# A change to a kernel

A Trainium2 kernel in raw Bass. Each change is traced through the code before it is run; then its result is given, and at the end why.

## The inputs

From the reference program:

~~~python
kernel_name = 'mk_adj_resnorm_d2_adj_r2_981c21'
_drawn_inputs = setup_inputs
def setup_inputs(seed: int=0):
    np.random.seed(seed)
    _w = jnp.asarray
    def _rec_inputs():
        import jax
        import jax.numpy as jnp
        _gk = jax.random.key(seed)
        x = -0.0002928 + 1 * jax.random.normal(jax.random.fold_in(_gk, 1), (4096, 256), jnp.float32)
        _a = jax.random.bernoulli(jax.random.fold_in(_gk, 2), 0.00195312, (4096, 4096))
        _a = jnp.logical_or(_a, jnp.eye(4096, dtype=bool))
        _af = _a.astype(jnp.float32)
        _af = _af * jax.random.uniform(jax.random.fold_in(_gk, 3), (4096, 4096), jnp.float32, 0.05, 1)
        adj = _af
        return (x, adj)
    x, adj = _rec_inputs()
    def _L0_gnn_setup():
        import jax, jax.numpy as jnp
        import numpy as np
        N_NODES = 4096
        DIM = 256
        key = jax.random.key(seed)
        k1, k2, k3, k4 = jax.random.split(key, 4)
        x = jax.random.normal(k1, (N_NODES, DIM), dtype=jnp.float32)
        adj = jax.random.uniform(k2, (N_NODES, N_NODES), dtype=jnp.float32)
        bound = 1.0 / np.sqrt(DIM)
        W = jax.random.uniform(k3, (DIM, DIM), minval=-bound, maxval=bound, dtype=jnp.float32)
        b = jax.random.uniform(k4, (DIM,), minval=-bound, maxval=bound, dtype=jnp.float32)
        return {'x': x, 'adj': adj, 'W': W, 'b': b}
    _L0_gnn_all = _L0_gnn_setup()
    _L0_gnn_in = {k: v for k, v in _L0_gnn_all.items() if k in ('W', 'b')}
    del _L0_gnn_all
    def _L1_gnn_setup():
        import jax, jax.numpy as jnp
        import numpy as np
        N = 4096
        D = 256
        key = jax.random.key(seed)
        ks = jax.random.split(key, 6)
        s = 1.0 / np.sqrt(D)
        return {'x': jax.random.normal(ks[0], (N, D), jnp.float32), 'spatial_encoding': jax.random.normal(ks[1], (N, N), jnp.float32), 'edge_encoding': jax.random.normal(ks[2], (N, N), jnp.float32), 'Wq': jax.random.normal(ks[3], (D, D), jnp.float32) * s, 'bq': jnp.zeros((D,), jnp.float32), 'Wk': jax.random.normal(ks[4], (D, D), jnp.float32) * s, 'bk': jnp.zeros((D,), jnp.float32), 'Wv': jax.random.normal(ks[5], (D, D), jnp.float32) * s, 'bv': jnp.zeros((D,), jnp.float32)}
    _L1_gnn_all = _L1_gnn_setup()
    _L1_gnn_in = {k: v for k, v in _L1_gnn_all.items() if k in ('Wq', 'bq', 'Wk', 'bk', 'Wv', 'bv')}
    del _L1_gnn_all
    return {'x': x, 'adj': adj, 'L0_gnn_W': _L0_gnn_in['W'], 'L0_gnn_b': _L0_gnn_in['b'], 'L1_gnn_Wq': _L1_gnn_in['Wq'], 'L1_gnn_bq': _L1_gnn_in['bq'], 'L1_gnn_Wk': _L1_gnn_in['Wk'], 'L1_gnn_bk': _L1_gnn_in['bk'], 'L1_gnn_Wv': _L1_gnn_in['Wv'], 'L1_gnn_bv': _L1_gnn_in['bv']}
def setup_inputs(seed=0):
    import zlib
    import numpy as np
    out = dict(_drawn_inputs(seed))
    spreads = {'L1_gnn_bq': (0.0, 0.8), 'L1_gnn_bk': (0.0, 0.8), 'L1_gnn_bv': (0.0, 0.1)}
    factors = {}
    for name, (base, spread) in spreads.items():
        noise = np.random.default_rng([zlib.crc32(name.encode()), seed]).standard_normal(out[name].shape)
        drawn = base * np.exp(spread * noise) if base else spread * noise
        out[name] = jnp.asarray(drawn.astype(out[name].dtype))
    for name, factor in factors.items():
        out[name] = (out[name] * factor).astype(out[name].dtype)
    return out
~~~

## The kernel

This version passes the check below. Parts that the changes do not touch are left out, as marked.

~~~python
import concourse.bass as bass
from concourse import mybir
from contextlib import ExitStack
N, D, P = 4096, 256, 128
TILES = N // P
HALVES = D // P
BANK = 512
GROUPS = N // BANK
GT = BANK // P
# ... lines 10 to 16 stand in the diff
NEWTON_STEPS = 3
F32 = mybir.dt.float32
F32R = mybir.dt.float32r
# ... lines 20 to 22 left out
AX_X = mybir.AxisListType.X
def two_layers(nc, xT, x, adjT, adj, w0T, wqT, wkT, wvT, b0, bq, bk, bv, eye, out):
    q_dram = nc.dram_tensor("q_scratch", (TILES, P, 2, HALVES, P), F32, kind="Internal").ap()
    x1_dram = nc.dram_tensor("x1_scratch", (TILES, P, D), F32, kind="Internal").ap()
# ... lines 27 to 50 stand in the diff
        for n in shape[1:]:
            words *= n
# ... lines 53 to 65 stand in the diff
    stats = little("stats", [P, 6])
    mean_var = little("mean_var", [P, 2])
# ... lines 68 to 77 stand in the diff
        def psum(name):
# ... lines 79 to 87 stand in the diff
        w0_ready = sem("w0_ready")
        wq_scaled = sem("wq_scaled")
        w_hi = sem("w_hi")
# ... lines 91 to 97 left out
        a_loaded = [sem(f"a_loaded{i}") for i in range(AC)]
# ... lines 99 to 101 left out
        agg_read = sem("agg_read")
        agg_biased = sem("agg_biased")
        x_loaded = [sem(f"x_loaded{i}") for i in range(2)]
        x_added = sem("x_added")
        x1_ready = sem("x1_ready")
        x1b_ready = sem("x1b_ready")
        x1_stored = [sem(f"x1_stored{i}") for i in range(2)]
        x1b_stored = [sem(f"x1b_stored{i}") for i in range(2)]
# ... lines 110 to 114 left out
        qkv_product = sem("qkv_product")
        qkv_hi = sem("qkv_hi")
# ... lines 117 to 130 stand in the diff
        sum_found = sem("sum_found")
        sum_inverted = sem("sum_inverted")
        o_half = sem("o_half")
        o_read = sem("o_read")
# ... lines 135 to 142 left out
        held = {name: sem(f"held_{name}") for name in ("vector", "gpsimd")}
        def hold(engine, name, semaphore, value):
# ... lines 145 to 153 stand in the diff
                sp.dma_start(x0_raw[:, slot], xT[2 * i + slot]).then_inc(x0_loaded[slot], 16)
            load_x0(0, 0, False)
            load_x0(0, 1, False)
            for n, w in enumerate((wqT, wkT, wvT)):
                sp.dma_start(w_raw[:, n + 1], w).then_inc(w_loaded, 16)
            sp.dma_start(b0_all[:, :], b0.partition_broadcast(P)).then_inc(const_loaded, 16)
            sp.dma_start(bv_all[:, :], bv.partition_broadcast(P)).then_inc(const_loaded, 16)
            sp.dma_start(bq_raw[:, :], bq).then_inc(const_loaded, 16)
            sp.dma_start(bk_col[:, :], bk).then_inc(const_loaded, 16)
            sp.dma_start(ident[:, :], eye).then_inc(const_loaded, 16)
            for c in range(AC):
                sp.dma_start(a_raw[:, c], adjT[0][:, c]).then_inc(a_loaded[c], 16)
# ... lines 166 to 175 left out
            with sp.Fori(1, TILES // 2) as i:
                for slot in range(2):
                    load_a(2 * i + slot)
                    sp.wait_ge(x_added, 2 * i + slot - 1)
                    sp.dma_start(resid[:, slot], x[2 * i + slot]).then_inc(x_loaded[slot], 16)
            sp.wait_ge(a_ready, AC * TILES)
            def load_group(i, slot, again):
                g = 2 * i + slot
                if again:
                    sp.wait_ge(g_transposed, HALVES * (g - 1))
                for s in range(2):
                    sp.wait_ge(x1_stored[s], 16 * GT // 2 * (g + 1))
                sp.dma_start(x1_group[:, slot], x1_dram[bass.ds(GT * g, GT)].rearrange("i p d -> p i d")
                             ).then_inc(g_loaded[slot], 16)
            load_group(0, 0, False)
            load_group(0, 1, False)
# ... lines 192 to 221 stand in the diff
                pe.matmul(bank, left(HI), right(HI), start=first, stop=False)
                pe.matmul(bank, left(HI), right(LO), start=False, stop=False)
                return pe.matmul(bank, left(LO), right(HI), start=False, stop=last)
            def project_rows(bank, slot, pair, w):
                for k in range(2):
                    rows = slice((2 * pair + k) * P, (2 * pair + k + 1) * P)
                    for h in range(HALVES):
                        done = three_passes(bank[:, k * D:(k + 1) * D],
# ... lines 230 to 234 left out
            def y_group(i, slot, again):
                g = 2 * i + slot
                pe.wait_ge(x0_split, g + 1)
                for pair in range(2):
                    bank = s_bank[2 * slot + pair]
# ... lines 240 to 248 left out
            def aggregate(t, slot, again):
                if again:
                    pe.wait_ge(agg_read, t - 1)
                for c in range(AC):
                    pe.wait_ge(a_ready, AC * t + c + 1)
                    for j in range(JA):
                        jt = c * JA + j
                        cols = slice(j * P, (j + 1) * P)
                        pe.matmul(o_bank[slot][:, :], a_split[:, slot, c, HI, cols], rhs_split[:, jt, :, :],
                                  start=(jt == 0), stop=False)
                        done = pe.matmul(o_bank[slot][:, D:2 * D], a_split[:, slot, c, LO, cols],
                                         rhs_split[:, jt, HI, :], start=False, stop=(jt == TILES - 1))
                    done.then_inc(a_used, 1)
            aggregate(0, 0, False)
            aggregate(1, 1, False)
# ... lines 264 to 273 stand in the diff
                for h in range(HALVES):
                    if again:
                        pe.wait_ge(g_split, HALVES * (g - 1) + h + 1)
                    for k in range(GT):
                        done = pe.transpose(t_bank[h][:, k * P:(k + 1) * P],
                                            x1_group[:, slot, k, h * P:(h + 1) * P], ident[:, :])
                    done.then_inc(g_transposed, 1)
            def project_columns(i, slot, which, again):
                g = 2 * i + slot
                for half in range(HALVES):
                    r = 2 * which + half
                    if again:
# ... lines 286 to 294 stand in the diff
                g = 2 * i + slot
                for pair in range(2):
# ... lines 297 to 311 stand in the diff
            qkv_group(0, 1, True, False)
            with pe.Fori(1, GROUPS // 2 - 1) as i:
                qkv_group(i, 0, True, False)
# ... lines 315 to 375 stand in the diff
                act.wait_ge(x0_loaded[slot], 16 * (i + 1))
                if again:
                    act.wait_ge(y_product, 2 * (g - 1))
                act.activation(xT_split[:, slot, HI], x0_raw[:, slot], ACT.Copy).then_inc(x0_hi, 1)
            def y_rows(i, slot):
# ... lines 381 to 387 stand in the diff
            with act.Fori(1, GROUPS // 2) as i:
                y_rows(i - 1, 0)
# ... lines 390 to 392 left out
            y_rows(GROUPS // 2 - 1, 0)
            y_rows(GROUPS // 2 - 1, 1)
            def a_tile(i, slot, again):
                t = 2 * i + slot
                for c in range(AC):
                    act.wait_ge(a_loaded[c], 16 * (t + 1))
                    if again:
                        act.wait_ge(a_used, AC * (t - 2) + c + 1)
                    act.activation(a_split[:, slot, c, HI], a_raw[:, c], ACT.Copy).then_inc(a_hi, 1)
# ... lines 402 to 404 left out
            for n in range(3):
                act.activation(w_split[:, n, HI], w_raw[:, n + 1], ACT.Copy).then_inc(w_hi, 1)
# ... lines 407 to 413 stand in the diff
                    act.wait_ge(g_transposed, HALVES * g + h + 1)
                    if again:
                        act.wait_ge(qkv_product, 6 * (g - 1))
                    act.activation(xT_split[:, slot, HI, h], t_bank[h][:, :], ACT.Copy).then_inc(g_hi, 1)
            def result_hi(i, slot, r, again):
                g = 2 * i + slot
                act.wait_ge(qkv_product, 6 * g + r + 1)
# ... lines 421 to 441 stand in the diff
            qkv_group(0, 1, False, False)
            with act.Fori(1, GROUPS // 2 - 1) as i:
                qkv_group(i, 0, True, False)
# ... lines 445 to 471 stand in the diff
                dve.bn_stats(stats[:, :], acc[:, :]).then_inc(ln_stats, 1)
                hold(dve, "vector", ln_stats, n + 1)
                dve.bn_aggr(mean_var[:, :], stats[:, :]).then_inc(ln_mean, 1)
                dve.wait_ge(ln_mean, n + 1)
                dve.tensor_scalar(var_eps[:, :], mean_var[:, 1:2], EPS, None, ALU.add).then_inc(ln_eps, 1)
# ... lines 477 to 480 left out
                dve.tensor_scalar(rstd[:, :].bitcast(I32), newton_a[:, :].bitcast(I32), -1.0,
                                  float(RSQRT_MAGIC), ALU.mult, ALU.add).then_inc(ln_seed, 1)
                dve.wait_ge(ln_seed, n + 1)
                for k in range(NEWTON_STEPS):
                    before = 3 * NEWTON_STEPS * n + 3 * k
# ... lines 486 to 489 left out
                    dve.wait_ge(ln_newton, before + 2)
                    dve.tensor_tensor(rstd[:, :], rstd[:, :], newton_a[:, :], ALU.mult).then_inc(ln_newton, 1)
                    dve.wait_ge(ln_newton, before + 3)
                return dve.tensor_scalar(write, acc[:, :], mean_var[:, 0:1], rstd[:, :], ALU.subtract, ALU.mult)
            def lo_part(out, whole, hi):
                return dve.tensor_tensor(out, whole, hi.bitcast(F32), ALU.subtract)
            dve.wait_ge(w0_hi, 1)
            lo_part(w0_split[:, LO], w_raw[:, 0], w0_split[:, HI]).then_inc(w0_ready, 1)
            def y_group(i, slot):
                dve.wait_ge(x0_hi, 2 * i + slot + 1)
                lo_part(xT_split[:, slot, LO], x0_raw[:, slot], xT_split[:, slot, HI]).then_inc(x0_split, 1)
            def y_rows(i, slot):
                for pair in range(2):
# ... lines 503 to 509 stand in the diff
            with dve.Fori(1, GROUPS // 2) as i:
                y_rows(i - 1, 0)
# ... lines 512 to 516 left out
            scale = 0.5 * D ** -0.5
            dve.wait_ge(const_loaded, 80)
            dve.tensor_scalar(bq_col[:, :], bq_raw[:, :], scale, None, ALU.mult)
            dve.tensor_scalar(w_raw[:, 1], w_raw[:, 1], scale, None, ALU.mult).then_inc(wq_scaled, 1)
# ... lines 521 to 524 left out
            def first_layer(i, slot, again):
                t = 2 * i + slot
                if again or slot == 1:
                    dve.wait_ge(x1_ready, t)
                dve.wait_ge(a_used, AC * (t + 1))
                dve.tensor_tensor(acc[:, :], o_bank[slot][:, D:2 * D], b0_all[:, :], ALU.add).then_inc(agg_biased, 1)
                dve.wait_ge(agg_biased, t + 1)
                dve.tensor_tensor(acc[:, :], o_bank[slot][:, 0:D], acc[:, :], ALU.add).then_inc(agg_read, 1)
                dve.wait_ge(agg_read, t + 1)
                dve.wait_ge(x_loaded[slot], 16 * (i + 1))
                dve.scalar_tensor_tensor(out=acc[:, :], in0=acc[:, :], scalar=0.0, in1=resid[:, slot, :],
                                         op0=ALU.max, op1=ALU.add).then_inc(x_added, 1)
                dve.wait_ge(x_added, t + 1)
                if again:
                    dve.wait_ge(x1_stored[slot], 16 * i)
                    dve.wait_ge(x1b_ready, t - 1)
                layer_norm(t, normed[:, slot, :]).then_inc(x1_ready, 1)
            a_tile(0, 0)
            a_tile(1, 1)
            for n in range(3):
                dve.wait_ge(w_hi, n + 1)
                lo_part(w_split[:, n, LO], w_raw[:, n + 1], w_split[:, n, HI]).then_inc(w_ready, 1)
            first_layer(0, 0, False)
            a_tile(2, 0)
            first_layer(0, 1, False)
            a_tile(3, 1)
            with dve.Fori(1, TILES // 2 - 1) as i:
                first_layer(i, 0, True)
                a_tile(2 * i + 2, 0)
# ... lines 554 to 561 stand in the diff
                    dve.wait_ge(g_hi, HALVES * g + h + 1)
                    lo_part(xT_split[:, slot, LO, h], t_bank[h][:, :], xT_split[:, slot, HI, h]).then_inc(g_split, 1)
            def result_lo(i, slot, r):
                g = 2 * i + slot
                dve.wait_ge(qkv_hi, 6 * g + r + 1)
# ... lines 567 to 622 stand in the diff
                dve.wait_ge(o_half, t + 1)
                dve.scalar_tensor_tensor(out=acc[:, :], in0=o_bank[slot][:, 0:D], scalar=inv_sum[:, :],
                                         in1=acc[:, :], op0=ALU.mult, op1=ALU.add).then_inc(o_read, 1)
                dve.wait_ge(o_read, t + 1)
            def second_norm(i, slot, again):
                if again:
                    dve.wait_ge(out_stored[slot], 16 * i)
# ... lines 630 to 655 stand in the diff
            with dve.Fori(2, TILES // 2 - 1) as i:
                step(i, 0, 3, False)
                step(i, 1, 3, False)
            step(TILES // 2 - 1, 0, 3, False)
            step(TILES // 2 - 1, 1, 3, True)
# ... lines 661 to 663 left out
        def _(pool):
# ... lines 665 to 679 left out
            with pool.Fori(0, GROUPS // 2) as i:
                for slot in range(2):
                    g = 2 * i + slot
                    hold(pool, "gpsimd", qkv_ready, 6 * g + HALVES)
                    for k in range(GT):
                        pool.dma_start(q_dram[GT * g + k].rearrange("p s h n -> p (s h) n"),
                                       q_stage[:, slot].bitcast(F32).rearrange("p s h n -> p (s h) n")[:, :, k * P:(k + 1) * P]
                                       ).then_inc(q_stored[slot], 16)
# ... lines 688 to 692 left out
            for slot in range(2):
                pool.wait_ge(out_stored[slot], 16 * TILES // 2)
def kernel(x, adj, L0_gnn_W, L0_gnn_b, L1_gnn_Wq, L1_gnn_bq, L1_gnn_Wk, L1_gnn_bk, L1_gnn_Wv, L1_gnn_bv):
# ... lines 696 to 702 stand in the diff
        return np.ascontiguousarray(np.asarray(b).reshape(HALVES, P).T)
    arrays = {
# ... lines 705 to 711 stand in the diff
        "wkT": features_first(L1_gnn_Wk),
        "wvT": features_first(L1_gnn_Wv),
        "b0": np.ascontiguousarray(L0_gnn_b),
# ... lines 715 to 717 left out
        "eye": np.eye(P, dtype=np.float32),
    }
    nc = bacc.Bacc("TRN2", target_bir_lowering=False, num_devices=1)
    args = [nc.dram_tensor(f"in_{name}", a.shape, mybir.dt.from_np(a.dtype), kind="ExternalInput").ap()
            for name, a in arrays.items()]
# ... lines 723 to 726 stand in the diff
~~~

## The check

Each version is built for the chip and then run in the instruction-level simulator with its race detector on. The run must end, and the outputs must be finite and agree with the reference within bounds. A version can fail by a data race, a semaphore race, a deadlock, NaN or inf, wrong values, a read of memory that it has not written, or a refusal by the build. The simulator fills memory that was never written with NaN and refuses most reads of bytes that still belong to an earlier tile. The race detector takes semaphore waits and drains, with what follows from them, as order. Queue order serves between TensorE's matmuls and transposes, except in the row-tile case below; on another engine it does not order a compute instruction's write after an earlier compute instruction's read, whatever the distance. It also counts as data races, when nothing orders them, two engines on one PSUM bank and 32-partition quadrant, reads included; two matmuls from different row tiles of one tiling mode into one bank and quadrant; and two Pool instructions in which different Q7 cores both read or both write the same 16 partitions, the cores being counted from each operand's start partition. A wait on an engine's compute instruction covers its earlier compute instructions. Most reads of SBUF or PSUM bytes last written under another tensor's name are refused, padding included.

## Change 1, to the kernel above

~~~diff
--- before.py
+++ after.py
@@ -10,7 +10,14 @@
 AC = 4
 ACW = N // AC
 JA = ACW // P
-SC = N // BANK
+SC = 4
+SCW = N // SC
+HC = N // BANK
+S = 32
+QUADS = P // S
+QW = N // QUADS
+PC = 4
+CT = TILES // PC
 EPS = 1e-5
 HI, LO = 0, 1
 RSQRT_MAGIC = 0x5F3759DF
@@ -27,24 +34,29 @@
     x1b_dram = nc.dram_tensor("x1_bv_scratch", (TILES, P, D), F32, kind="Internal").ap()
     base = (nc.sbuf_base + 63) // 64 * 64
     KB = 1024
-    R_RHS, R_K, R_S, R_ADJ, R_SPLIT, R_Q, R_SMALL = (base + k * KB for k in (0, 64, 128, 160, 176, 192, 196))
+    R_RHS, R_K, R_SPLIT, R_Q, R_WORK, R_SMALL = (base + k * KB for k in (0, 64, 128, 144, 148, 196))
     def at(name, shape, dt, offset):
         return nc.alloc_sbuf_tensor_at(name, shape, dt, offset=offset)
     rhs_split = at("rhs_split", [P, TILES, 2, D], F32R, R_RHS)
     a_split = at("a_split", [P, 2, AC, 2, ACW], F32R, R_K)
     k_split = at("k_split", [P, 2, HALVES, N], F32R, R_K)
-    a_raw = at("a_raw", [P, AC, ACW], F32, R_S)
-    x1_group = at("x1_group", [P, 2, GT, D], F32, R_S)
-    q_stage = at("q_stage", [P, 2, 2, HALVES, BANK], F32R, R_S + 8 * KB)
-    w_raw = at("w_raw", [P, 4, HALVES, D], F32, R_S + 24 * KB)
-    scores = at("scores", [P, 2, N], F32, R_S)
-    x0_raw = at("x0_raw", [P, 2, HALVES, BANK], F32, R_ADJ)
-    w_split = at("w_split", [P, 3, 2, HALVES, D], F32R, R_ADJ)
-    adj_ring = at("adj_ring", [P, AC, ACW], F32, R_ADJ)
     xT_split = at("xT_split", [P, 2, 2, HALVES, BANK], F32R, R_SPLIT)
     pT_split = at("pT_split", [P, 4, 2, GT, P], F32R, R_SPLIT)
     w0_split = at("w0_split", [P, 2, HALVES, D], F32R, R_Q)
     q_tile = at("q_tile", [P, 2, 2, HALVES, P], F32R, R_Q)
+    a_raw = at("a_raw", [P, AC, ACW], F32, R_WORK)
+    w_raw = at("w_raw", [P, 4, HALVES, D], F32, R_WORK + 16 * KB)
+    x0_raw = at("x0_raw", [P, 2, HALVES, BANK], F32, R_WORK + 24 * KB)
+    x1_group = at("x1_group", [P, 2, GT, D], F32, R_WORK)
+    q_stage = at("q_stage", [P, 2, 2, HALVES, BANK], F32R, R_WORK + 8 * KB)
+    w_split = at("w_split", [P, 3, 2, HALVES, D], F32R, R_WORK + 24 * KB)
+    b0_all = at("b0_all", [P, D], F32, R_WORK + 36 * KB)
+    bv_all = at("bv_all", [P, D], F32, R_WORK + 37 * KB)
+    x1b = at("x1b", [P, 2, D], F32, R_WORK + 38 * KB)
+    scores = at("scores", [P, N], F32, R_WORK)
+    dealt = at("dealt", [P, QUADS, QW], F32, R_WORK + 16 * KB)
+    pT = at("pT", [P, 2, CT, P], F32, R_WORK + 32 * KB)
+    adj_ring = at("adj_ring", [P, 2, SCW], F32, R_WORK + 40 * KB)
     small = [R_SMALL]
     def little(name, shape, dt=F32):
         words = 1
@@ -53,13 +65,10 @@
         t = at(name, shape, dt, small[0])
         small[0] += (4 * words + 31) // 32 * 32
         return t
-    b0_all = little("b0_all", [P, D])
-    bv_all = little("bv_all", [P, D])
     ident = little("ident", [P, P])
     resid = little("resid", [P, 2, D])
     acc = little("acc", [P, D])
     normed = little("normed", [P, 2, D])
-    x1b = little("x1b", [P, 2, D])
     bq_raw = little("bq_raw", [P, HALVES])
     bq_col = little("bq_col", [P, HALVES])
     bk_col = little("bk_col", [P, HALVES])
@@ -68,10 +77,10 @@
     var_eps = little("var_eps", [P, 1])
     newton_a = little("newton_a", [P, 1])
     rstd = little("rstd", [P, 1])
-    row_max8 = little("row_max8", [P, SC])
+    row_max_of = little("row_max_of", [P, SC])
     row_max = little("row_max", [P, 1])
     neg_max = little("neg_max", [P, 2, 1])
-    row_sum8 = little("row_sum8", [P, 2, SC])
+    row_sum_of = little("row_sum_of", [P, 2, SC])
     row_sum = little("row_sum", [P, 1])
     inv_sum = little("inv_sum", [P, 1])
     with ExitStack() as ctx:
@@ -79,9 +88,11 @@
             return ctx.enter_context(nc.psum_tensor(name, [P, BANK], F32))
         def sem(name):
             return ctx.enter_context(nc.semaphore(name))
-        s_bank = [psum(f"s_bank{i}") for i in range(4)]
+        s_pair = [ctx.enter_context(nc.psum_tensor(f"s_pair{i}", [P, 2, BANK], F32)) for i in range(2)]
+        s_bank = [s_pair[i // 2][:, i % 2, :] for i in range(4)]
         t_bank = [psum(f"t_bank{i}") for i in range(2)]
         o_bank = [psum(f"o_bank{i}") for i in range(2)]
+        w0_loaded = sem("w0_loaded")
         w_loaded = sem("w_loaded")
         const_loaded = sem("const_loaded")
         w0_hi = sem("w0_hi")
@@ -117,14 +128,15 @@
         qkv_ready = sem("qkv_ready")
         q_stored = [sem(f"q_stored{i}") for i in range(2)]
         q_loaded = [sem(f"q_loaded{i}") for i in range(2)]
-        adj_loaded = [sem(f"adj_loaded{i}") for i in range(AC)]
+        adj_loaded = [sem(f"adj_loaded{i}") for i in range(2)]
+        p_dealt = [sem(f"p_dealt{i}") for i in range(QUADS)]
         x1b_loaded = [sem(f"x1b_loaded{i}") for i in range(2)]
         s_product = sem("s_product")
         s_ready = sem("s_ready")
         max_found = sem("max_found")
         max_ready = sem("max_ready")
         p_ready = sem("p_ready")
-        p_transposed = sem("p_transposed")
+        pT_raw = sem("pT_raw")
         pT_hi = sem("pT_hi")
         pT_ready = sem("pT_ready")
         pv_done = sem("pv_done")
@@ -145,9 +157,14 @@
             engine.wait_ge(semaphore, value)
             engine.sem_inc(held[name], 1)
         block = ctx.enter_context(nc.Block())
+        def by_quadrant(bank):
+            return bank.rearrange("p (a n) -> p a n", a=QUADS)
+        def k_nodes(i, slot, part, half):
+            return (k_split[:, part, half, :].rearrange("p (a n) -> p a n", a=QUADS)
+                    [:, :, bass.ds((2 * i + slot) * P, P)])
         @block.sync
         def _(sp):
-            sp.dma_start(w_raw[:, 0], w0T).then_inc(w_loaded, 16)
+            sp.dma_start(w_raw[:, 0], w0T).then_inc(w0_loaded, 16)
             def load_x0(i, slot, again):
                 if again:
                     sp.wait_ge(x0_split, 2 * i + slot - 1)
@@ -192,30 +209,50 @@
             with sp.Fori(1, GROUPS // 2) as i:
                 for slot in range(2):
                     load_group(i, slot, True)
-            sp.wait_ge(x_added, TILES)
-            for s in range(2):
-                sp.wait_ge(x1b_stored[s], 16 * TILES // 2)
-                sp.wait_ge(q_stored[s], 16 * GT * GROUPS // 2)
+            def load_adj(t, c):
+                sp.dma_start(adj_ring[:, c % 2], adj[t][:, bass.ds(c * SCW, SCW)]).then_inc(adj_loaded[c % 2], 16)
+            load_adj(0, 0)
+            load_adj(0, 1)
+            for slot in range(2):
+                sp.wait_ge(q_stored[slot], 16 * GT)
             for slot in range(2):
                 sp.dma_start(q_tile[:, slot].bitcast(F32), q_dram[slot]).then_inc(q_loaded[slot], 16)
-            sp.wait_ge(qkv_product, 6 * GROUPS)
-            for c in range(AC):
-                sp.dma_start(adj_ring[:, c], adj[0][:, bass.ds(c * ACW, ACW)]).then_inc(adj_loaded[c], 16)
+            sp.wait_ge(x_added, TILES)
+            for slot in range(2):
+                sp.wait_ge(x1b_stored[slot], 16 * TILES // 2)
             for slot in range(2):
                 sp.dma_start(resid[:, slot], x1b_dram[slot]).then_inc(x1b_loaded[slot], 16)
-            def load_adj(t):
-                for c in range(AC):
-                    sp.wait_ge(s_ready, SC * (t - 1) + SC // AC * (c + 1))
-                    sp.dma_start(adj_ring[:, c], adj[t][:, bass.ds(c * ACW, ACW)]).then_inc(adj_loaded[c], 16)
-            load_adj(1)
-            with sp.Fori(1, TILES // 2) as i:
-                for slot in range(2):
-                    t = 2 * i + slot
-                    sp.wait_ge(s_product, SC * (t - 1))
-                    sp.dma_start(q_tile[:, slot].bitcast(F32), q_dram[t]).then_inc(q_loaded[slot], 16)
-                    load_adj(t)
+                sp.wait_ge(q_stored[slot], 16 * GT * GROUPS // 2)
+            def feed(i, slot, before, last):
+                t = 2 * i + slot
+                for c in (2, 3):
+                    sp.wait_ge(s_ready, SC * t + c - 1)
+                    load_adj(t, c)
+                if not last:
+                    if before >= 1:
+                        sp.wait_ge(s_product, SC * t)
+                        sp.dma_start(q_tile[:, 1 - slot].bitcast(F32), q_dram[t + 1]
+                                     ).then_inc(q_loaded[1 - slot], 16)
+                    for c in (0, 1):
+                        sp.wait_ge(s_ready, SC * t + c + 3)
+                        load_adj(t + 1, c)
+                if before >= 2:
                     sp.wait_ge(o_read, t - 1)
                     sp.dma_start(resid[:, slot], x1b_dram[t]).then_inc(x1b_loaded[slot], 16)
+                for a in range(QUADS):
+                    if a == 0 and before >= 1:
+                        sp.wait_ge(pT_raw, PC * t)
+                    sp.wait_ge(p_ready, SC * t + a + 1)
+                    for q in range(QUADS):
+                        sp.dma_start(dealt[a * S:(a + 1) * S, q, :],
+                                     scores[q * S:(q + 1) * S, a * QW:(a + 1) * QW]).then_inc(p_dealt[a], 16)
+            feed(0, 0, 0, False)
+            feed(0, 1, 1, False)
+            with sp.Fori(1, TILES // 2 - 1) as i:
+                feed(i, 0, 2, False)
+                feed(i, 1, 2, False)
+            feed(TILES // 2 - 1, 0, 2, False)
+            feed(TILES // 2 - 1, 1, 2, True)
         @block.tensor
         def _(pe):
             def three_passes(bank, left, right, first, last):
@@ -264,10 +301,9 @@
             with pe.Fori(1, TILES // 2) as i:
                 aggregate(2 * i, 0, True)
                 aggregate(2 * i + 1, 1, True)
-            result_bank = s_bank + o_bank
+            result_bank = s_bank + [o[:, :] for o in o_bank]
             pe.wait_ge(const_loaded, 80)
             pe.wait_ge(w_ready, 3)
-            pe.wait_ge(agg_read, TILES)
             def transpose_group(i, slot, again):
                 g = 2 * i + slot
                 pe.wait_ge(g_loaded[slot], 16 * (i + 1))
@@ -286,9 +322,12 @@
                         pe.wait_ge(qkv_ready, 6 * (g - 1) + r + 1)
                     feats = slice(half * P, (half + 1) * P)
                     for h in range(HALVES):
-                        done = three_passes(result_bank[r][:, :],
+                        done = three_passes(result_bank[r],
                                             lambda part: w_split[:, which, part, h, feats],
-                                            lambda part: xT_split[:, slot, part, h, :],
+                                            lambda part: (
+                                                xT_split[:, slot, part, h, :] if which == 0 else
+                                                xT_split[:, slot, part, h, :].rearrange(
+                                                    "p (w a j) -> p a w j", w=GT, a=QUADS)),
                                             h == 0, h == HALVES - 1)
                     done.then_inc(qkv_product, 1)
             def project_v(i, slot, again):
@@ -297,15 +336,17 @@
                     r = 4 + pair
                     if again:
                         pe.wait_ge(qkv_ready, 6 * (g - 1) + r + 1)
+                    elif pair == 0:
+                        pe.wait_ge(agg_read, TILES)
                     project_rows(result_bank[r], slot, pair,
                                  lambda part, h: w_split[:, 2, part, h, :]).then_inc(qkv_product, 1)
             def qkv_group(i, slot, again, last):
                 g = 2 * i + slot
                 pe.wait_ge(g_split, HALVES * (g + 1))
                 project_columns(i, slot, 0, again)
-                project_columns(i, slot, 1, again)
                 if not last:
                     transpose_group(i + slot, 1 - slot, True)
+                project_columns(i, slot, 1, again)
                 project_v(i, slot, again)
             transpose_group(0, 0, False)
             qkv_group(0, 0, False, False)
@@ -315,61 +356,50 @@
                 qkv_group(i, 1, True, False)
             qkv_group(GROUPS // 2 - 1, 0, True, False)
             qkv_group(GROUPS // 2 - 1, 1, True, True)
+            def score(i, slot, again):
+                t = 2 * i + slot
+                pe.wait_ge(q_loaded[slot], 16 * (i + 1))
+                for c in range(SC):
+                    if again or c >= 2:
+                        pe.wait_ge(s_ready, SC * t + c - 1)
+                    for b in range(2):
+                        cols = slice((2 * c + b) * BANK, (2 * c + b + 1) * BANK)
+                        for h in range(HALVES):
+                            done = three_passes(s_bank[2 * (c % 2) + b],
+                                                lambda part: q_tile[:, slot, part, h, :],
+                                                lambda part: k_split[:, part, h, cols],
+                                                h == 0, h == HALVES - 1)
+                    done.then_inc(s_product, 1)
+            def attend(t, slot, again):
+                if again:
+                    pe.wait_ge(o_read, t - 1)
+                for c in range(HC):
+                    pe.wait_ge(pT_ready, HC * t + c + 1)
+                    for k in range(GT):
+                        jt = c * GT + k
+                        pe.matmul(o_bank[slot][:, :], pT_split[:, c % 4, HI, k, :], rhs_split[:, jt, :, :],
+                                  start=(jt == 0), stop=False)
+                        done = pe.matmul(o_bank[slot][:, D:2 * D], pT_split[:, c % 4, LO, k, :],
+                                         rhs_split[:, jt, HI, :], start=False, stop=(jt == TILES - 1))
+                    done.then_inc(pv_done, 1)
+            pe.wait_ge(qkv_ready, 6 * (GROUPS - 1) + 4)
+            score(0, 0, False)
+            score(0, 1, True)
             pe.wait_ge(qkv_ready, 6 * GROUPS)
-            def score(i, slot, c, again):
-                t = 2 * i + slot
-                if c == 0:
-                    pe.wait_ge(q_loaded[slot], 16 * (i + 1))
-                if again or c >= 4:
-                    pe.wait_ge(s_ready, SC * t + c - 3)
-                cols = slice(c * BANK, (c + 1) * BANK)
-                for h in range(HALVES):
-                    done = three_passes(s_bank[c % 4][:, :],
-                                        lambda part: q_tile[:, slot, part, h, :],
-                                        lambda part: k_split[:, part, h, cols],
-                                        h == 0, h == HALVES - 1)
-                done.then_inc(s_product, 1)
-            def transpose_p(t, slot, c, again):
-                pe.wait_ge(p_ready, SC * t + c + 1)
-                if again or c >= 2:
-                    pe.wait_ge(pT_ready, SC * t + c - 1)
-                for k in range(GT):
-                    lo = c * BANK + k * P
-                    done = pe.transpose(t_bank[c % 2][:, k * P:(k + 1) * P], scores[:, slot, lo:lo + P], ident[:, :])
-                done.then_inc(p_transposed, 1)
-            def attend(t, slot, c, again):
-                if c == 0 and again:
-                    pe.wait_ge(o_read, t - 1)
-                pe.wait_ge(pT_ready, SC * t + c + 1)
-                for k in range(GT):
-                    jt = c * GT + k
-                    pe.matmul(o_bank[slot][:, :], pT_split[:, c % 4, HI, k, :], rhs_split[:, jt, :, :],
-                              start=(jt == 0), stop=False)
-                    done = pe.matmul(o_bank[slot][:, D:2 * D], pT_split[:, c % 4, LO, k, :],
-                                     rhs_split[:, jt, HI, :], start=False, stop=(jt == TILES - 1))
-                done.then_inc(pv_done, 1)
-            def step(i, slot, before, last):
-                t = 2 * i + slot
-                ahead = (i + slot, 1 - slot)
-                for c in range(SC + 2):
-                    if c < SC and not last:
-                        score(*ahead, c, True)
-                    if 1 <= c <= SC:
-                        transpose_p(t, slot, c - 1, before >= 1)
-                    if c >= 2:
-                        attend(t, slot, c - 2, before >= 2)
-            for c in range(SC):
-                score(0, 0, c, False)
-            step(0, 0, 0, False)
-            step(0, 1, 1, False)
+            attend(0, 0, False)
+            score(1, 0, True)
+            attend(1, 1, False)
             with pe.Fori(1, TILES // 2 - 1) as i:
-                step(i, 0, 2, False)
-                step(i, 1, 2, False)
-            step(TILES // 2 - 1, 0, 2, False)
-            step(TILES // 2 - 1, 1, 2, True)
+                score(i, 1, True)
+                attend(2 * i, 0, True)
+                score(i + 1, 0, True)
+                attend(2 * i + 1, 1, True)
+            score(TILES // 2 - 1, 1, True)
+            attend(TILES - 2, 0, True)
+            attend(TILES - 1, 1, True)
         @block.scalar
         def _(act):
-            act.wait_ge(w_loaded, 64)
+            act.wait_ge(w0_loaded, 16)
             act.activation(w0_split[:, HI], w_raw[:, 0], ACT.Copy).then_inc(w0_hi, 1)
             def y_group(i, slot, again):
                 g = 2 * i + slot
@@ -381,7 +411,7 @@
                 for pair in range(2):
                     act.wait_ge(y_product, 2 * (2 * i + slot) + pair + 1)
                     act.activation(rhs_split[:, bass.ds(GT * (2 * i + slot) + 2 * pair, 2), HI, :],
-                                   s_bank[2 * slot + pair][:, :].rearrange("p (k d) -> p k d", k=2),
+                                   s_bank[2 * slot + pair].rearrange("p (k d) -> p k d", k=2),
                                    ACT.Copy).then_inc(y_hi, 1)
             y_group(0, 0, False)
             y_group(0, 1, False)
@@ -407,7 +437,7 @@
             with act.Fori(1, TILES // 2) as i:
                 a_tile(i, 0, True)
                 a_tile(i, 1, True)
-            result_bank = s_bank + o_bank
+            result_bank = s_bank + [o[:, :] for o in o_bank]
             def group_hi(i, slot, again):
                 g = 2 * i + slot
                 for h in range(HALVES):
@@ -421,21 +451,21 @@
                 if r < 2:
                     if again:
                         act.wait_ge(q_stored[slot], 16 * GT * i)
-                    act.activation(q_stage[:, slot, HI, r], result_bank[r][:, :], ACT.Identity,
+                    act.activation(q_stage[:, slot, HI, r], result_bank[r], ACT.Identity,
                                    bias=bq_col[:, r:r + 1]).then_inc(qkv_hi, 1)
                 elif r < 4:
-                    act.activation(k_split[:, HI, r - 2, bass.ds(g * BANK, BANK)], result_bank[r][:, :],
-                                   ACT.Identity, bias=bk_col[:, r - 2:r - 1]).then_inc(qkv_hi, 1)
+                    act.activation(k_nodes(i, slot, HI, r - 2), by_quadrant(result_bank[r]), ACT.Identity,
+                                   bias=bk_col[:, r - 2:r - 1]).then_inc(qkv_hi, 1)
                 else:
                     act.activation(rhs_split[:, bass.ds(GT * g + 2 * (r - 4), 2), HI, :],
-                                   result_bank[r][:, :].rearrange("p (k d) -> p k d", k=2),
+                                   result_bank[r].rearrange("p (k d) -> p k d", k=2),
                                    ACT.Copy).then_inc(qkv_hi, 1)
             def qkv_group(i, slot, again, last):
-                for r in range(4):
+                for r in range(2):
                     result_hi(i, slot, r, again)
                 if not last:
                     group_hi(i + slot, 1 - slot, again or slot == 1)
-                for r in (4, 5):
+                for r in range(2, 6):
                     result_hi(i, slot, r, again)
             group_hi(0, 0, False)
             qkv_group(0, 0, False, False)
@@ -445,27 +475,34 @@
                 qkv_group(i, 1, True, False)
             qkv_group(GROUPS // 2 - 1, 0, True, False)
             qkv_group(GROUPS // 2 - 1, 1, True, True)
-            def step(i, slot, first):
-                t = 2 * i + slot
-                for c in range(SC + 1):
-                    if c < SC:
-                        if c == 0:
-                            act.wait_ge(max_ready, t + 1)
-                        s = scores[:, slot, c * BANK:(c + 1) * BANK]
-                        act.activation(s, s, ACT.Exp, bias=neg_max[:, slot, :], scale=2.0,
-                                       accum_out=row_sum8[:, slot, c:c + 1]).then_inc(p_ready, 1)
-                    if c >= 1:
-                        k = c - 1
-                        act.wait_ge(p_transposed, SC * t + k + 1)
-                        if not (first and k < 4):
-                            act.wait_ge(pv_done, SC * t + k - 3)
-                        act.activation(pT_split[:, k % 4, HI].rearrange("p k n -> p (k n)"),
-                                       t_bank[k % 2][:, :], ACT.Copy).then_inc(pT_hi, 1)
-            step(0, 0, True)
-            step(0, 1, False)
-            with act.Fori(1, TILES // 2) as i:
-                step(i, 0, False)
-                step(i, 1, False)
+            def exp(t, slot, c):
+                if c == 0:
+                    act.wait_ge(max_ready, t + 1)
+                s = scores[:, c * SCW:(c + 1) * SCW]
+                act.activation(s, s, ACT.Exp, bias=neg_max[:, slot, :], scale=2.0,
+                               accum_out=row_sum_of[:, slot, c:c + 1]).then_inc(p_ready, 1)
+            def pT_hi_part(t, c, again):
+                act.wait_ge(pT_raw, PC * t + c // 2 + 1)
+                if again or c >= 4:
+                    act.wait_ge(pv_done, HC * t + c - 3)
+                act.activation(pT_split[:, c % 4, HI], pT[:, c // 2 % 2, c % 2 * GT:(c % 2 + 1) * GT],
+                               ACT.Copy).then_inc(pT_hi, 1)
+            def step(t, slot, before, last):
+                for c in range(4):
+                    pT_hi_part(t, c, before >= 1)
+                for c in range(SC):
+                    if not last:
+                        exp(t + 1, 1 - slot, c)
+                    pT_hi_part(t, 4 + c, True)
+            for c in range(SC):
+                exp(0, 0, c)
+            step(0, 0, 0, False)
+            step(1, 1, 1, False)
+            with act.Fori(1, TILES // 2 - 1) as i:
+                step(2 * i, 0, 2, False)
+                step(2 * i + 1, 1, 2, False)
+            step(TILES - 2, 0, 2, False)
+            step(TILES - 1, 1, 2, True)
         @block.vector
         def _(dve):
             def layer_norm(n, write):
@@ -503,7 +540,7 @@
                     dve.wait_ge(y_hi, 2 * (2 * i + slot) + pair + 1)
                     rows = bass.ds(GT * (2 * i + slot) + 2 * pair, 2)
                     lo_part(rhs_split[:, rows, LO, :],
-                            s_bank[2 * slot + pair][:, :].rearrange("p (k d) -> p k d", k=2),
+                            s_bank[2 * slot + pair].rearrange("p (k d) -> p k d", k=2),
                             rhs_split[:, rows, HI, :]).then_inc(y_ready, 1)
             y_group(0, 0)
             y_group(0, 1)
@@ -554,8 +591,7 @@
                 first_layer(i, 1, True)
                 a_tile(2 * i + 3, 1)
             first_layer(TILES // 2 - 1, 0, True)
-            first_layer(TILES // 2 - 1, 1, True)
-            result_bank = s_bank + o_bank
+            result_bank = s_bank + [o[:, :] for o in o_bank]
             def group_lo(i, slot):
                 g = 2 * i + slot
                 for h in range(HALVES):
@@ -567,56 +603,66 @@
                 if r < 4:
                     hi, lo, bias = (
                         (q_stage[:, slot, HI, r], q_stage[:, slot, LO, r], bq_col[:, r:r + 1]) if r < 2 else
-                        (k_split[:, HI, r - 2, bass.ds(g * BANK, BANK)],
-                         k_split[:, LO, r - 2, bass.ds(g * BANK, BANK)], bk_col[:, r - 2:r - 1]))
-                    dve.scalar_tensor_tensor(out=lo, in0=result_bank[r][:, :], scalar=bias, in1=hi.bitcast(F32),
+                        (k_nodes(i, slot, HI, r - 2), k_nodes(i, slot, LO, r - 2), bk_col[:, r - 2:r - 1]))
+                    whole = result_bank[r] if r < 2 else by_quadrant(result_bank[r])
+                    dve.scalar_tensor_tensor(out=lo, in0=whole, scalar=bias, in1=hi.bitcast(F32),
                                              op0=ALU.add, op1=ALU.subtract).then_inc(qkv_ready, 1)
                 else:
                     rows = bass.ds(GT * g + 2 * (r - 4), 2)
-                    lo_part(rhs_split[:, rows, LO, :], result_bank[r][:, :].rearrange("p (k d) -> p k d", k=2),
+                    lo_part(rhs_split[:, rows, LO, :], result_bank[r].rearrange("p (k d) -> p k d", k=2),
                             rhs_split[:, rows, HI, :]).then_inc(qkv_ready, 1)
             def qkv_group(i, slot, last):
-                for r in range(4):
+                for r in range(2):
                     result_lo(i, slot, r)
                 if not last:
                     group_lo(i + slot, 1 - slot)
-                for r in (4, 5):
+                for r in range(2, 6):
                     result_lo(i, slot, r)
             group_lo(0, 0)
+            first_layer(TILES // 2 - 1, 1, True)
             with dve.Fori(0, GROUPS // 2 - 1) as i:
                 qkv_group(i, 0, False)
                 qkv_group(i, 1, False)
             qkv_group(GROUPS // 2 - 1, 0, False)
             qkv_group(GROUPS // 2 - 1, 1, True)
-            def add_adj(t, slot, c, again):
-                if c % 2 == 0:
-                    dve.wait_ge(adj_loaded[c // 2], 16 * (t + 1))
-                if c == 0 and again:
-                    dve.wait_ge(p_transposed, SC * (t - 1))
+            def add_adj(i, slot, c, again):
+                t = 2 * i + slot
+                dve.wait_ge(adj_loaded[c % 2], 32 * t + 16 * (c // 2 + 1))
+                if again:
+                    dve.wait_ge(p_dealt[c], 16 * QUADS * t)
                 hold(dve, "vector", s_product, SC * t + c + 1)
-                cols = slice(c * BANK, (c + 1) * BANK)
-                dve.tensor_tensor_reduce(out=scores[:, slot, cols], in0=s_bank[c % 4][:, :],
-                                         in1=adj_ring[:, c // 2, (c % 2) * BANK:(c % 2 + 1) * BANK],
+                dve.tensor_tensor_reduce(out=scores[:, c * SCW:(c + 1) * SCW],
+                                         in0=s_pair[c % 2].rearrange("p b n -> p (b n)"),
+                                         in1=adj_ring[:, c % 2, :],
                                          scale=1.0, scalar=-3.0e38, op0=ALU.add, op1=ALU.max,
-                                         accum_out=row_max8[:, c:c + 1]).then_inc(s_ready, 1)
+                                         accum_out=row_max_of[:, c:c + 1]).then_inc(s_ready, 1)
             def whole_max(t, slot):
                 dve.wait_ge(s_ready, SC * (t + 1))
-                dve.tensor_reduce(row_max[:, :], row_max8[:, :], AX_X, ALU.max).then_inc(max_found, 1)
+                dve.tensor_reduce(row_max[:, :], row_max_of[:, :], AX_X, ALU.max).then_inc(max_found, 1)
                 dve.wait_ge(max_found, t + 1)
                 dve.tensor_scalar(neg_max[:, slot, :], row_max[:, :], -2.0, None, ALU.mult).then_inc(max_ready, 1)
+            def transpose_p(t, c, again):
+                if again or c >= 2:
+                    dve.wait_ge(pT_ready, HC * t + 2 * c - 2)
+                if c == 0:
+                    for a in range(QUADS):
+                        dve.wait_ge(p_dealt[a], 16 * QUADS * (t + 1))
+                dve.transpose(pT[:, c % 2].rearrange("p w (q i) -> p q w i", q=QUADS),
+                              dealt[:, :, c * CT * S:(c + 1) * CT * S].rearrange("p q (w i) -> p q w i", i=S)
+                              ).then_inc(pT_raw, 1)
             def pT_lo(t, c):
-                dve.wait_ge(pT_hi, SC * t + c + 1)
-                hi, lo = (pT_split[:, c % 4, part].rearrange("p k n -> p (k n)") for part in (HI, LO))
-                lo_part(lo, t_bank[c % 2][:, :], hi).then_inc(pT_ready, 1)
+                dve.wait_ge(pT_hi, HC * t + c + 1)
+                lo_part(pT_split[:, c % 4, LO], pT[:, c // 2 % 2, c % 2 * GT:(c % 2 + 1) * GT],
+                        pT_split[:, c % 4, HI]).then_inc(pT_ready, 1)
             def residual(i, slot, again):
                 t = 2 * i + slot
                 if again:
                     dve.wait_ge(out_ready, t)
-                dve.tensor_reduce(row_sum[:, :], row_sum8[:, slot, :], AX_X, ALU.add).then_inc(sum_found, 1)
+                dve.tensor_reduce(row_sum[:, :], row_sum_of[:, slot, :], AX_X, ALU.add).then_inc(sum_found, 1)
                 dve.wait_ge(sum_found, t + 1)
                 dve.reciprocal(inv_sum[:, :], row_sum[:, :]).then_inc(sum_inverted, 1)
                 dve.wait_ge(sum_inverted, t + 1)
-                dve.wait_ge(pv_done, SC * (t + 1))
+                dve.wait_ge(pv_done, HC * (t + 1))
                 dve.wait_ge(x1b_loaded[slot], 16 * (i + 1))
                 dve.scalar_tensor_tensor(out=acc[:, :], in0=o_bank[slot][:, D:2 * D], scalar=inv_sum[:, :],
                                          in1=resid[:, slot, :], op0=ALU.mult, op1=ALU.add).then_inc(o_half, 1)
@@ -630,26 +676,35 @@
                 layer_norm(TILES + 2 * i + slot, normed[:, slot, :]).then_inc(out_ready, 1)
             def step(i, slot, before, last):
                 t = 2 * i + slot
-                behind = (i - 1 + slot, 1 - slot)
-                for c in range(SC + 1):
-                    if c < SC and not last:
-                        add_adj(t + 1, 1 - slot, c, before >= 1)
-                        if c == SC - 1:
-                            whole_max(t + 1, 1 - slot)
-                    if c >= 1:
-                        pT_lo(t, c - 1)
-                    if c == 2 and before >= 1:
-                        residual(*behind, before >= 2)
-                    if c == 4 and before >= 1:
-                        second_norm(*behind, before >= 3)
+                behind, ahead = (i - 1 + slot, 1 - slot), (i + slot, 1 - slot)
+                for c in range(PC):
+                    transpose_p(t, c, before >= 1)
+                    if c < 2:
+                        pT_lo(t, 2 * c)
+                        pT_lo(t, 2 * c + 1)
+                    if not last:
+                        add_adj(*ahead, c, True)
+                if not last:
+                    whole_max(t + 1, 1 - slot)
+                if before >= 1:
+                    residual(*behind, before >= 2)
+                pT_lo(t, 4)
+                pT_lo(t, 5)
+                if before >= 1:
+                    second_norm(*behind, before >= 3)
+                pT_lo(t, 6)
+                pT_lo(t, 7)
+            for slot in range(2):
+                dve.wait_ge(q_stored[slot], 16 * GT * GROUPS // 2)
+                dve.wait_ge(x1_stored[slot], 16 * TILES // 2)
+            dve.wait_ge(x1b_ready, TILES)
+            dve.wait_ge(x1_ready, TILES)
+            for slot in range(2):
+                dve.wait_ge(x1b_stored[slot], 16 * TILES // 2)
             for c in range(SC):
                 add_adj(0, 0, c, False)
             whole_max(0, 0)
             step(0, 0, 0, False)
-            for slot in range(2):
-                dve.wait_ge(x1_stored[slot], 16 * TILES // 2)
-            dve.wait_ge(x1b_ready, TILES)
-            dve.wait_ge(x1_ready, TILES)
             step(0, 1, 1, False)
             step(1, 0, 2, False)
             step(1, 1, 3, False)
@@ -696,7 +751,11 @@
     import numpy as np
     import concourse.bacc as bacc
     from concourse.bass_utils import run_bass_kernel_spmd
-    x, adj = np.asarray(x), np.asarray(adj)
+    def tile_order(a):
+        a = np.asarray(a)
+        return a.reshape(QUADS, TILES, S, -1).transpose(1, 0, 2, 3).reshape(a.shape)
+    x, adj = tile_order(x), tile_order(adj)
+    adj_tiled = tile_order(adj.T).T
     def features_first(w):
         return np.ascontiguousarray(np.asarray(w).T.reshape(HALVES, P, D).transpose(1, 0, 2))
     def column(b):
@@ -705,7 +764,7 @@
         "xT": np.ascontiguousarray(x.reshape(GROUPS, BANK, HALVES, P).transpose(0, 3, 2, 1)),
         "x": np.ascontiguousarray(x.reshape(TILES, P, D)),
         "adjT": np.ascontiguousarray(
-            adj.reshape(TILES, P, AC, JA, P).transpose(0, 4, 2, 3, 1)).reshape(TILES, P, AC, ACW),
+            adj_tiled.reshape(TILES, P, AC, JA, P).transpose(0, 4, 2, 3, 1)).reshape(TILES, P, AC, ACW),
         "adj": np.ascontiguousarray(adj.reshape(TILES, P, N)),
         "w0T": features_first(L0_gnn_W),
         "wqT": features_first(L1_gnn_Wq),
@@ -723,4 +782,4 @@
     out = nc.dram_tensor("out", (TILES, P, D), F32, kind="ExternalOutput").ap()
     two_layers(nc, *args, out)
     r = run_bass_kernel_spmd(nc, [{f"in_{name}": a for name, a in arrays.items()}], core_ids=[0])
-    return r.results[0]["out"].reshape(N, D)
+    return np.ascontiguousarray(r.results[0]["out"].reshape(TILES, QUADS, S, D).transpose(1, 0, 2, 3)).reshape(N, D)
~~~

### Trace

1. The diff in order.
 - Constants: SC becomes 4, SCW=1024, HC=8, S=32, QUADS=4, QW=1024, PC=4, CT=8.
 - SBUF map: work buffers share R_WORK (148–196 KB); `dealt` and `pT` are added there, and `b0_all`, `bv_all` and `x1b` move there.
 - Small region: `row_max8` and `row_sum8` become 4-wide.
 - PSUM: `s_pair` holds two 2-bank tensors.
 - Semaphores: `w0_loaded`, `p_dealt`, `pT_raw` added; `adj_loaded` shrinks to 2.
 - Helpers `by_quadrant`, `k_nodes`.
 - SP: w0 on its own semaphore; `feed` loads adj, q and x1b, and deals scores.
 - PE: column projection reorders nodes; P transposes removed; `score`/`attend` per tile.
 - ACT: waits `w0_loaded`; `exp`, `pT_hi_part`, new `step`.
 - DVE: last `first_layer` moved; `add_adj`, `transpose_p`, `pT_lo`, new `step`.
 - Host: `tile_order` in, its inverse out.

2. Offsets within R_WORK, in KB: a_raw 0–16, w_raw 16–24, x0_raw 24–32, x1_group 0–8, q_stage 8–24, w_split 24–36, b0/bv 36–38, x1b 38–40, scores 0–16, dealt 16–32, pT 32–40, adj_ring 40–48. `adj_ring` shares with nothing, so `load_adj(0, 0)` needs no wait. The region ends at 196 KB, where R_SMALL starts. The small region lost b0, bv and x1b, so it shrank.

3. Can q_stage slot 1 (16–24) overwrite w_raw too early? ACT writes it after `qkv_product`, and PE waits `w_ready` 3 first, which follows the DVE reads of w_raw. It closes. Slot 0 over a_raw closes through PE's `a_ready` waits inside `aggregate`.

4. Can scores, dealt and pT overwrite live data? DVE waits `q_stored` to 16*4*8/2 = 256 per slot, `x1b_ready` 32 and `x1b_stored` 256 per slot before `add_adj(0, 0, ...)`. SP waits the same `q_stored` totals before `feed`. PE reads of x1_group and w_split precede `s_product`. These close.

5. Node order. A deal writes dealt[a*32+j, q, n] = scores[q*32+j, a*1024+n]. The 32×32 transpose then gives pT[a*32+m, w, q*32+i] for key a*1024+32w+m. `tile_order` puts exactly that node at tile w, row a*32+m, so rhs_split rows agree. `k_nodes` places group g at offset 128g inside each quadrant, and the moving operand `p a w j` yields that order in the bank. adj keeps original columns; `adj_tiled` permutes both sides for adjT. The host inverse matches. Values agree.

6. Operands. The transpose has one partition dimension and [4, 8, 32] on both sides, in blocks of 32, SBUF to SBUF; the Trainium skill's VectorE page allows only 32×32 blocks, which is what is used. The score read spans two adjacent banks with one PSUM input, and adj is in SBUF. No refusal is evident; the Trainium skill does not say whether this fp32 strided transpose has a builder limit.

7. Scores have one buffer. For tile 1, chunk 0: `dve.wait_ge(p_dealt[c], 16 * QUADS * t)` is 64, all four deals of tile 0's chunk 0. The deals wait `p_ready` 1..4, so exp is finished. dealt is rewritten only after `pT_raw` 4t. Tile 2 deals cannot feed tile 1's `p_dealt` waits, since they start after `pT_raw` 8. It closes, and the middle and last trips have the same shape.

8. adj counts: tile 0 chunk 2 waits adj_loaded[0] at 32; the reload waits `s_ready` 1. Tile 1 chunk 0 waits 48, its load waiting `s_ready` 3. Tile 31 chunk 3 waits 32*31+32 = 1024 = 64 loads of 16. q_tile slot 0 is reloaded for tile 2 after `s_product` 4, when tile 0's scores are done. These close.

9. Deadlock? PE runs score 0, score 1, attend 0, score 2, attend 1. DVE step 0 needs score 1 and the deals of tile 0; step 1 needs score 2, which follows attend 0, fed by step 0. `feed(2)` waits `o_read` 1 from residual(0), done in step 1. No cycle appears.

10. w_raw loading. Formerly ACT's `act.wait_ge(w_loaded, 64)` covered all four weights and passed order on through `w0_hi` to DVE. Now it is `act.wait_ge(w0_loaded, 16)`. DVE then runs `dve.wait_ge(const_loaded, 80)` and `dve.tensor_scalar(w_raw[:, 1], w_raw[:, 1], scale, ...)`. The weight DMAs were issued before the constants, but the Trainium skill's DMA page says completion is not FIFO per issuing engine; whether `const_loaded` covers them is open. Is there another wait on `w_loaded`? None is printed; neighbouring lines are left out, so this one stays a suspicion. A left-out wait at 48 would close it.

11. Row sums. In DVE `step`, behind is tile t-1 and ahead is tile t+1, both in slot `1 - slot`. The new order is `whole_max(t + 1, 1 - slot)`, then `residual(*behind, before >= 2)`. Question: can ACT overwrite row sums before `residual` reads them?
 First case, DVE step t=1: `whole_max(2, 0)` raises `max_ready` to 3. Only then does `residual` of tile 0 run `dve.tensor_reduce(row_sum[:, :], row_sum_of[:, slot, :], AX_X, ALU.add)` on slot 0.
 ACT in `step(1, 1, 1, False)` does `pT_hi_part(1, 0..3)`, waiting `pT_raw` up to 6 and `pv_done` up to 8, then `exp(2, 0, 0)` waits `max_ready` 3 and writes `accum_out=row_sum_of[:, slot, c:c + 1]` for slot 0.

12. Does any other wait order that pair? `pT_raw` 6 is raised by the second transpose of tile 1, before `whole_max`. `pv_done` 8 comes from attend(0), which needs `pT_ready` of tile 0, earlier still. `max_ready` 3 is raised before the reduce. ACT never waits `sum_found` or `o_read` before this exp. On the other side, the reduce has no wait at all after `whole_max` when `again` is False. So ACT's write and DVE's read of row_sum_of slot 0 are unordered. Replaced code had `residual` at c == 2 and `whole_max` at c == SC-1, so the reduce came before the `max_ready` that released exp. The middle trip t=10 repeats it: tiles 9 and 11, both slot 1.

13. Would timing save it? The reduce is four elements long and an exp over 1024 elements delivers its accumulator late, so values probably survive, but the detector takes order from waits and drains, and none exists.

14. Remaining: `neg_max[slot]` rewritten by `whole_max(t+1)` was last read by exp(t-1), ordered through `p_ready`, deals and `p_dealt`. pT halves: `transpose_p(t, c)` waits `pT_ready` 8t+2c-2, after the ACT and DVE reads of that half. pT_split slots wait `pv_done`. The moved `first_layer(31)` is met by PE's `agg_read` 32 before o_bank is reused in `project_v`. These close.

15. Weighing. The row_sum_of hazard is certain on every schedule as missing order, and follows from printed lines alone. The w_raw hazard, if there is one, would be met sooner in time and would likewise be a data race, but depends on left-out lines. Both point the same way. The forecast is a data race, with ACT's accumulator write of tile t+1 against DVE's row-sum read of tile t-1 as the firm case.

Verdict before the run: it fails with a data race (chance of passing: 5 in 100).

### Result

The version failed with a data race.

~~~text
RaceCondition: Single-core race (core 0)
WRITE(row_sum_of_84) without proper synchronization with prior op READ(row_sum_of_84) which is DVE instruction #849, but this WRITE is only synchronized with DVE instructions through #848.
Prior Instruction I-3794 : DVE TensorReduce out=[dt.float32@row_sum_85_set:[[1, 128], [1, 1]]] in=[dt.float32@row_sum_of_84_set:[[8, 128], [1, 4]]] op=AluOpType.add axis=AxisListType.X  update:S[sum_found]++1
Current Instruction I-2757 : ACT Activation wait:S[max_ready]>=3 out=[dt.float32@scores_65_set:[[4096, 128], [1, 1024]], dt.float32@row_sum_of_84_set:[[8, 128], [1, 1]]] in=[dt.float32@scores_65_set:[[4096, 128], [1, 1024]], dt.float32@neg_max_83_set:[[2, 128], [1, 1]], 2, 0] func=ActivationFunctionType.Exp  update:S[p_ready]++1
Prior Instruction Traceback:
  File 
~~~

## Trying a fix

Steps 11 and 12 found it: ACT's tile 2 exp, I-2757, waits `max_ready` 3 (DVE through #848), while tile 0's `row_sum_of` reduce is #849. Putting `residual` before `whole_max` should cure it. Step 10's weight loads may need their own wait as well. The traceback is cut.

~~~diff
--- before.py
+++ after.py
@@ -554,4 +554,5 @@
             scale = 0.5 * D ** -0.5
             dve.wait_ge(const_loaded, 80)
+            dve.wait_ge(w_loaded, 48)
             dve.tensor_scalar(bq_col[:, :], bq_raw[:, :], scale, None, ALU.mult)
             dve.tensor_scalar(w_raw[:, 1], w_raw[:, 1], scale, None, ALU.mult).then_inc(wq_scaled, 1)
@@ -685,8 +686,8 @@
                     if not last:
                         add_adj(*ahead, c, True)
+                if before >= 1:
+                    residual(*behind, before >= 2)
                 if not last:
                     whole_max(t + 1, 1 - slot)
-                if before >= 1:
-                    residual(*behind, before >= 2)
                 pT_lo(t, 4)
                 pT_lo(t, 5)
~~~

The `max_ready` increment now follows the row-sum read, so every exp into that slot is ordered after it. `residual` of tile t-1 needs `attend` of t-1, which the tensor engine runs before the scores of t+1 that `add_adj` already consumed, so no cycle arises. Three weight loads reach exactly 48. The remaining risk is a fault in later tiles or the left-out tail that this early stop hid. Chance of passing: 87 in 100.

The patched version passed the check.

The run confirms that reading the sums before `max_ready` cures the reported race; nothing was run on a chip. It gives up an overlap: tile t+1's maximum and exp now wait behind tile t-1's whole `residual`, `x1b_loaded` included. By the same rule, moving just its reduce above `whole_max` should also serve. The `w_loaded` wait was a guess at left-out lines, was not tested alone and is unproven.

## Why change 1 failed

The deciding rule, from the message and the check's text, is that a wait on an engine's compute instruction covers its earlier compute instructions and nothing later. Before the change the tile's `residual` ran at `c == 2` and `whole_max` at `c == SC - 1`, so the read came before the increment that releases the next write into that slot.

On a chip the order is equally absent, and the Trainium skill's overview calls unsynchronised access a real hazard. A four-element reduce queued straight after would probably beat an accumulator filled over 1024 elements; harm is unclear, not run.

The trace in hindsight. Steps 11 and 12 decided it, and both hold. Recounted: `pT_raw` 6, `pv_done` 8, `q_stored` 256, adj 1024, and tiles 9 and 11 in slot 1 at t=10. Step 10 rested on left-out lines. The failing run went past the `w_raw` reads to tile 2's exp without naming them, so for the check those loads were most likely ordered already; the patched version adds a wait there and so does not settle whether it was needed. Its pass does settle step 6's doubt about the strided fp32 transpose for the check. Step 13's timing remark was a guess and stays not run.

To carry over. When a software-pipelined step is reordered, check for each double-buffered slot that the last read of the old tile comes before the semaphore increment that releases the other engine's write into that slot, since a wait covers only instructions up to that increment.
